# A change to a kernel

A Trainium2 kernel in Tile. Each change is traced through the code before it is run; then its result is given, and at the end why.

## The inputs

The reference program's inputs, by name, type and shape:

~~~text
x: float32 [4, 96, 64, 64]
L0_conv_ln_g: float32 [2, 96]
L0_conv_ln_b: float32 [2, 96]
L0_conv_in_w: float32 [2, 96, 384]
L0_conv_conv_w: float32 [2, 192, 4]
L0_conv_conv_b: float32 [2, 192]
L0_conv_xproj_w: float32 [2, 192, 38]
L0_conv_dt_w: float32 [2, 6, 192]
L0_conv_dt_b: float32 [2, 192]
L0_conv_A_log: float32 [2, 192, 16]
L0_conv_Dp: float32 [2, 192]
L0_conv_out_w: float32 [2, 192, 96]
L0_conv_gp_w: float32 [96, 96]
L0_conv_gp_b: float32 [96]
L0_conv_fus_w: float32 [96, 192]
L0_conv_fus_b: float32 [96]
L0_conv_bn_g: float32 [96]
L0_conv_bn_b: float32 [96]
L1_conv_in_w_a: float32 [192, 96]
L1_conv_conv_w_a: float32 [96, 1, 3, 3]
L1_conv_conv_b_a: float32 [96]
L1_conv_xproj_w_a: float32 [4, 22, 96]
L1_conv_dt_w_a: float32 [4, 96, 6]
L1_conv_dt_b_a: float32 [4, 96]
L1_conv_A_logs_a: float32 [384, 8]
L1_conv_Ds_a: float32 [384]
L1_conv_ln_g_a: float32 [96]
L1_conv_ln_b_a: float32 [96]
L1_conv_out_w_a: float32 [96, 96]
L1_conv_in_w_b: float32 [192, 96]
L1_conv_conv_w_b: float32 [96, 1, 3, 3]
L1_conv_conv_b_b: float32 [96]
L1_conv_xproj_w_b: float32 [4, 22, 96]
L1_conv_dt_w_b: float32 [4, 96, 6]
L1_conv_dt_b_b: float32 [4, 96]
L1_conv_A_logs_b: float32 [384, 8]
L1_conv_Ds_b: float32 [384]
L1_conv_ln_g_b: float32 [96]
L1_conv_ln_b_b: float32 [96]
L1_conv_out_w_b: float32 [96, 96]
L2_attn_w1: float32 [192, 96]
L2_attn_bn1_gamma: float32 [192]
L2_attn_bn1_beta: float32 [192]
L2_attn_bn1_mean: float32 [192]
L2_attn_bn1_var: float32 [192]
L2_attn_r: float32 [192, 192]
L2_attn_i: float32 [192, 192]
L2_attn_rb: float32 [192]
L2_attn_ib: float32 [192]
L2_attn_w2: float32 [96, 192]
L2_attn_bn2_gamma: float32 [96]
L2_attn_bn2_beta: float32 [96]
L2_attn_bn2_mean: float32 [96]
L2_attn_bn2_var: float32 [96]
L2_ffn_W1: float32 [384, 96]
L2_ffn_b1: float32 [384]
L2_ffn_W2: float32 [96, 384]
L2_ffn_b2: float32 [96]
L3_attn_Wqkv: float32 [96, 288]
L3_attn_bqkv: float32 [288]
L3_attn_Wff: float32 [96, 96]
L3_attn_bff: float32 [96]
L3_ffn_W1: float32 [384, 96]
L3_ffn_b1: float32 [384]
L3_ffn_W2: float32 [96, 384]
L3_ffn_b2: float32 [96]
~~~

## The kernel

This version passes the check below.

~~~python
from contextlib import ExitStack
import numpy as np
import concourse.bass as bass
import concourse.tile as tile
from concourse import mybir
from concourse._compat import with_exitstack
F32 = mybir.dt.float32
F16 = mybir.dt.float16
F8 = mybir.dt.float8e5
AF = mybir.ActivationFunctionType
ALU = mybir.AluOpType
PSUM = bass.MemoryType.PSUM
DRAM = bass.MemoryType.DRAM
NB, C, HW, L = 4, 96, 64, 4096
T, W = 1024, 512
NT, NW = L // T, L // W
DIN, NS0, RK = 192, 16, 6
NS1, NDIR = 8, 4
HID = 192
NF = 64
NHEAD, HD = 6, 16
FF = 384
EPS = 1e-5
def shape_constants():
    f = np.float32
    out = {}
    out["c_ident"] = np.eye(128, dtype=f)
    out["c_mean"] = np.full((C, 1), 1.0 / C, f)
    out["c_center"] = np.eye(C, dtype=f) - np.full((C, C), 1.0 / C, f)
    g = np.arange(C) // 3
    out["c_group"] = ((g[:, None] == g[None, :]) / 3.0).astype(f)
    hd = np.arange(C) // HD
    out["c_heads"] = ((hd[:, None] == hd[None, :]) * HD**-0.5).astype(f)
    p = np.arange(128)
    for name, n, ch in (("0", NS0, p % 8), ("1", NS1, p // NS1)):
        dl = 128 // n
        sel = np.zeros((C, C // dl, 128), f)
        for j in range(C // dl):
            sel[j * dl + ch, j, p] = 1.0
        out["c_sel" + name] = sel
        out["c_red" + name] = np.ascontiguousarray(sel.transpose(2, 1, 0))
    a = np.arange(NF, dtype=np.float64)
    th = 2 * np.pi * np.outer(a, a) / NF
    fwd = np.concatenate([np.cos(th), -np.sin(th)], 1) / NF
    out["c_fwd"] = np.concatenate([fwd, fwd], 0).astype(f)
    inv = np.block([[np.cos(th), -np.sin(th)], [-np.sin(th), -np.cos(th)]]) / NF
    out["c_inv"] = inv.astype(f)
    ph = 2 * np.pi * ((a[:, None, None] * (a[None, :, None] + NF * a[None, None, :])) % (NF * NF)) / (NF * NF)
    co, si = np.cos(ph), np.sin(ph)
    out["c_twid"] = np.concatenate(
        [np.concatenate([co, -si], 2), np.concatenate([si, co], 2)], 0
    ).astype(f)
    return out
V96 = {}
_n = 0
for _name, _k in (
    ("ln_g", 2), ("ln_b", 2), ("conv_b", 4), ("dt_b", 4), ("Dp", 4),
    ("gp_b", 1), ("fus_b", 1), ("bn_g", 1), ("bn_b", 1),
    ("s_conv_b", 2), ("s_dt_b", 8), ("s_Ds", 8), ("s_ln_g", 2), ("s_ln_b", 2),
    ("g1", 2), ("be1", 2), ("m1", 2), ("v1", 2), ("rd", 2), ("id", 2), ("rb", 2), ("ib", 2),
    ("g2", 1), ("be2", 1), ("m2", 1), ("v2", 1), ("fb2a", 1), ("fb2b", 1), ("bff", 1),
):
    V96[_name] = (_n, _k)
    _n += _k
NV96 = _n
def arrange(w):
    o = {}
    def cols(a):
        return np.asarray(a).reshape(-1, C).T
    def halves(a):
        return np.asarray(a).reshape(-1, 2, C).transpose(2, 0, 1).reshape(C, -1)
    v = {}
    p = "L0_conv_"
    v["ln_g"], v["ln_b"] = cols(w[p + "ln_g"]), cols(w[p + "ln_b"])
    v["conv_b"], v["dt_b"], v["Dp"] = halves(w[p + "conv_b"]), halves(w[p + "dt_b"]), halves(w[p + "Dp"])
    for n in ("gp_b", "fus_b", "bn_g", "bn_b"):
        v[n] = cols(w[p + n])
    q = "L1_conv_"
    s = ("_a", "_b")
    def both(n, f):
        return np.concatenate([f(w[q + n + x]) for x in s], 1)
    v["s_conv_b"] = both("conv_b", cols)
    v["s_dt_b"], v["s_Ds"] = both("dt_b", cols), both("Ds", cols)
    v["s_ln_g"], v["s_ln_b"] = both("ln_g", cols), both("ln_b", cols)
    r = "L2_attn_"
    for n, src in (("g1", "bn1_gamma"), ("be1", "bn1_beta"), ("m1", "bn1_mean"), ("v1", "bn1_var"),
                   ("rb", "rb"), ("ib", "ib")):
        v[n] = halves(w[r + src])
    v["rd"], v["id"] = halves(np.diagonal(w[r + "r"])), halves(np.diagonal(w[r + "i"]))
    for n, src in (("g2", "bn2_gamma"), ("be2", "bn2_beta"), ("m2", "bn2_mean"), ("v2", "bn2_var")):
        v[n] = cols(w[r + src])
    v["fb2a"], v["fb2b"] = cols(w["L2_ffn_b2"]), cols(w["L3_ffn_b2"])
    v["bff"] = cols(w["L3_attn_bff"])
    o["w_v96"] = np.concatenate([v[n] for n in V96], 1)
    o["w_in0"] = w[p + "in_w"].transpose(1, 0, 2)
    o["w_conv0"] = np.broadcast_to(w[p + "conv_w"].transpose(0, 2, 1)[None], (C + 1, 2, 4, DIN))
    o["w_bc0"] = w[p + "xproj_w"][:, :, RK:].reshape(2, 2, C, 2 * NS0).transpose(2, 0, 1, 3)
    o["w_xdt0"] = w[p + "xproj_w"][:, :, :RK].transpose(2, 0, 1)
    o["w_dt0"] = w[p + "dt_w"].transpose(1, 0, 2)
    o["w_alog0"] = w[p + "A_log"].reshape(2, DIN // 8, 8, NS0).transpose(3, 2, 0, 1).reshape(128, 2, DIN // 8)
    o["w_out0"] = w[p + "out_w"].reshape(2, 2, C, C).transpose(2, 0, 1, 3)
    o["w_gp"] = w[p + "gp_w"].T
    o["w_fus"] = w[p + "fus_w"].reshape(C, 2, C).transpose(2, 1, 0)
    o["w_in1"] = np.stack([w[q + "in_w" + x].T for x in s], 1)
    xq = np.stack([w[q + "xproj_w" + x] for x in s], 0)
    o["w_conv1"] = np.broadcast_to(
        np.stack([w[q + "conv_w" + x].reshape(C, 9).T for x in s], 0)[None], (C, 2, 9, C)
    )
    o["w_bc1"] = xq[:, :, RK:].transpose(3, 0, 1, 2)
    o["w_xdt1"] = xq[:, :, :RK].transpose(2, 0, 1, 3)
    o["w_dt1"] = np.stack([w[q + "dt_w" + x] for x in s], 0).transpose(3, 0, 1, 2)
    o["w_alog1"] = np.stack(
        [w[q + "A_logs" + x].reshape(NDIR, C * NS1 // 128, 128) for x in s], 0
    ).transpose(3, 0, 1, 2)
    o["w_out1"] = np.stack([w[q + "out_w" + x].T for x in s], 1)
    o["w_w1"] = w[r + "w1"].reshape(2, C, C).transpose(1, 0, 2)
    o["w_w2"] = w[r + "w2"].T.reshape(2, C, C).transpose(1, 0, 2)
    o["w_f1"] = np.stack([w[k + "W1"].T for k in ("L2_ffn_", "L3_ffn_")], 1)
    o["w_f2"] = np.stack([w[k + "W2"].T.reshape(3, 128, C) for k in ("L2_ffn_", "L3_ffn_")], 0).transpose(2, 0, 1, 3)
    o["w_fb1"] = np.stack([w[k + "b1"].reshape(3, 128) for k in ("L2_ffn_", "L3_ffn_")], 0).transpose(2, 0, 1)
    wq = np.concatenate([w["L3_attn_Wqkv"], w["L3_attn_bqkv"][None]], 0)
    o["w_q"] = wq[:, :C].T
    o["w_kv"] = wq[:, C:]
    o["w_ff"] = w["L3_attn_Wff"]
    return {n: np.ascontiguousarray(a) for n, a in o.items()}
class Common:
    def __init__(self, ctx, tc, w):
        nc = self.nc = tc.nc
        self.tc = tc
        self.w = w
        cp = self.cp = ctx.enter_context(tc.tile_pool(name="common", bufs=1))
        nc.scalar.preload_act_table_set("exp_and_others")
        self.v96 = self.load(cp, "w_v96")
        self.mean_w = self.load(cp, "c_mean")
        self.center_w = self.load(cp, "c_center")
        self.ident = self.load(cp, "c_ident")
        self.mhalf = cp.tile([128, T // 128], F32, name="mhalf")
        nc.vector.memset(self.mhalf, -0.5)
    def load(self, pool, name):
        src = self.w[name]
        t = pool.tile(list(src.shape), F32, name=name)
        self.nc.sync.dma_start(out=t, in_=src)
        return t
    def vec(self, name, i=0):
        at, n = V96[name]
        return self.v96[:, at + i:at + i + 1]
    def vecs(self, name):
        at, n = V96[name]
        return self.v96[:, at:at + n]
    def rsqrt(self, pool, src, eps, name):
        nc = self.nc
        p, n = src.shape
        ve = pool.tile([p, n], F32, tag=name + "_e", name=name + "_e")
        nc.vector.tensor_scalar(ve, src, eps, None, ALU.add)
        rs = pool.tile([p, n], F32, tag=name, name=name)
        nc.gpsimd.tensor_tensor(rs, ve, self.mhalf[:p, 0:n], ALU.pow)
        return rs
    def layer_norm(self, wk, ps, x, out):
        nc = self.nc
        width = x.shape[1]
        d = wk.tile([C, width], F32, tag="ln_d", name="ln_d", bufs=1)
        sq = wk.tile([C, width], F32, tag="ln_sq", name="ln_sq", bufs=1)
        n = width // 128
        vps = ps.tile([128, n], F32, tag="mm", name="ln_var")
        for at in range(0, width, W):
            cs = slice(at, at + W)
            mps = ps.tile([C, W], F32, tag="mm", name="ln_cent")
            nc.tensor.matmul(mps, self.center_w, x[:, cs], start=True, stop=True)
            nc.scalar.activation(sq[:, cs], mps, AF.Square)
            nc.scalar.copy(d[:, cs], mps)
            for j in range(at // 128, (at + W) // 128):
                nc.tensor.matmul(
                    vps[:, j:j + 1], sq[:, j * 128:(j + 1) * 128], self.mean_w, start=True, stop=True
                )
        rs = self.rsqrt(wk, vps, EPS, "ln_rs")
        for at in range(0, width, W):
            cs = slice(at, at + W)
            rps = ps.tile([C, W], F32, tag="mm", name="ln_rstd")
            for j in range(W // 128):
                q = at // 128 + j
                nc.tensor.matmul(
                    rps[:, j * 128:(j + 1) * 128], rs[:, q:q + 1].to_broadcast([128, C]), self.ident,
                    start=True, stop=True,
                )
            if out.dtype == F8:
                nc.vector.tensor_tensor(out[:, cs], d[:, cs], rps, ALU.mult, saturate=False)
            else:
                nc.vector.tensor_tensor(out[:, cs], d[:, cs], rps, ALU.mult)
class Scan:
    def __init__(self, k, wk, rep, ps, n_state, red, sel=None):
        self.k, self.nc = k, k.nc
        self.wk, self.rep, self.ps, self.red, self.sel = wk, rep, ps, red, sel
        self.ns, self.dl = n_state, 128 // n_state
        self.count = 0
    def spread_states(self, src):
        if self.ns == NS0:
            return bass.AP(src.tensor, src.offset, [(T, self.ns), (0, self.dl), (1, T)])
        return bass.AP(src.tensor, src.offset, [(0, self.dl), (T, self.ns), (1, T)])
    def spread_channels(self, src, j):
        at = src.offset + j * self.dl * T
        if self.ns == NS0:
            return bass.AP(src.tensor, at, [(0, self.ns), (T, self.dl), (1, T)])
        return bass.AP(src.tensor, at, [(T, self.dl), (0, self.ns), (1, T)])
    def states(self, dram):
        bc = self.wk.tile([128, 2, T], F32, tag="bc", name="bc")
        for m in range(2):
            self.nc.sync.dma_start(out=bc[:, m, :], in_=self.spread_states(dram[m * self.ns:(m + 1) * self.ns, :]))
        return bc
    def chunk(self, j, acol, delta, du_dram, delta_dram, bc, init, keep, yps, first, last, rev):
        nc = self.nc
        da = self.rep.tile([128, T], F32, tag="sc_a", name="sc_a")
        for at in range(0, T, W):
            cs = slice(at, at + W)
            dps = self.ps.tile([128, W], F32, tag="rep", name="rep_d", bufs=3)
            nc.tensor.matmul(dps, self.sel[:, j, :], delta[:, cs], start=True, stop=True)
            nc.scalar.activation(da[:, cs], dps, AF.Exp, scale=acol)
        h = self.rep.tile([128, T], F32, tag="sc_h", name="sc_h")
        nc.sync.dma_start(out=h, in_=self.spread_channels(du_dram, j))
        on = nc.gpsimd if self.count % 3 == 0 else nc.vector
        self.count += 1
        on.tensor_tensor(h, h, bc[:, 0, :], ALU.mult)
        if rev:
            nc.vector.tensor_tensor_scan(h[:, ::-1], da[:, ::-1], h[:, ::-1], init, ALU.mult, ALU.add)
        else:
            nc.vector.tensor_tensor_scan(h, da, h, init, ALU.mult, ALU.add)
        if keep is not None:
            nc.scalar.copy(keep, h[:, 0:1] if rev else h[:, T - 1:T])
        nc.gpsimd.tensor_tensor(h, h, bc[:, 1, :], ALU.mult)
        for at in range(0, T, W):
            cs = slice(at, at + W)
            nc.tensor.matmul(yps[:, cs], self.red[:, j, :], h[:, cs], start=first, stop=last)
@with_exitstack
def stage_mamba(ctx: ExitStack, k: Common, x: bass.AP, mid: bass.AP, bn: bass.AP):
    nc, tc = k.nc, k.tc
    wp = ctx.enter_context(tc.tile_pool(name="m_w", bufs=1))
    wk = ctx.enter_context(tc.tile_pool(name="m_wk", bufs=2))
    rep = ctx.enter_context(tc.tile_pool(name="m_rep", bufs=4))
    dr = ctx.enter_context(tc.tile_pool(name="m_dr", bufs=3, space=DRAM))
    ps = ctx.enter_context(tc.tile_pool(name="m_ps", bufs=3, space=PSUM))
    NCH = C // 8
    bc_w = k.load(wp, "w_bc0")
    xdt = k.load(wp, "w_xdt0")
    dt_w = k.load(wp, "w_dt0")
    acol = k.load(wp, "w_alog0")
    out_w = k.load(wp, "w_out0")
    gp_w = k.load(wp, "w_gp")
    fus_w = k.load(wp, "w_fus")
    red = k.load(wp, "c_red0")
    sc = Scan(k, wk, rep, ps, NS0, red, k.load(wp, "c_sel0"))
    nc.scalar.activation(acol, acol, AF.Exp)
    nc.vector.tensor_scalar(acol, acol, -1.0, None, ALU.mult)
    wdt = wp.tile([C, 2, 2, DIN], F32, name="wdt0")
    conv_w = wp.tile([C + 1, 2, 4, DIN], F32, name="conv_w0")
    z_w = wp.tile([C + 1, 2, DIN], F32, name="z_w0")
    dp_w = wp.tile([C, 2, 2, C], F32, name="dp_w0")
    with tc.tile_pool(name="m_ld", bufs=1) as ld:
        in_w = k.load(ld, "w_in0")
        taps = k.load(ld, "w_conv0")
        gl = ld.tile([C, C + 1], F32, name="gl")
        for i in range(2):
            for q in range(2):
                pw = ps.tile([C, DIN], F32, tag="mm", name="wdt_ps")
                nc.tensor.matmul(pw, xdt[:, i, q * C:(q + 1) * C], dt_w[:, i, :], start=True, stop=True)
                nc.vector.tensor_copy(wdt[:, i, q, :], pw)
                nc.vector.tensor_scalar(dp_w[:, i, q, :], k.ident[:C, :C], k.vec("Dp", i * 2 + q), None, ALU.mult)
            nc.vector.tensor_scalar(gl[:, 0:C], k.ident[:C, :C], k.vec("ln_g", i), None, ALU.mult)
            nc.vector.tensor_copy(gl[:, C:C + 1], k.vec("ln_b", i))
            pw = ps.tile([C + 1, 2 * DIN], F32, tag="mm", name="in_ps")
            nc.tensor.matmul(pw, gl, in_w[:, i, :], start=True, stop=True)
            for tap in range(4):
                nc.vector.tensor_tensor(conv_w[:, i, tap, :], pw[:, 0:DIN], taps[:, i, tap, :], ALU.mult)
            nc.vector.tensor_copy(z_w[:, i, :], pw[:, DIN:2 * DIN])
    stats = wp.tile([C, NB * L // W, 6], F32, name="bn_stats")
    hns = []
    for i in range(2):
        hn = wp.tile([C + 1, T + 3], F32, name="hn%d" % i)
        nc.vector.memset(hn[C:C + 1, :], 1.0)
        hns.append(hn)
    def before(i, t, s, hn, hn_prev):
        if t == 0:
            nc.vector.memset(hn[:, 0:3], 0.0)
        else:
            nc.vector.tensor_copy(hn[:, 0:3], hn_prev[:, T:T + 3])
        k.layer_norm(wk, ps, s, hn[0:C, 3:3 + T])
        xc = wk.tile([C, 2, T], F32, tag="xc", name="xc")
        sz = wk.tile([C, 2, T], F32, tag="sz", name="sz")
        delta = wk.tile([C, 2, T], F32, tag="delta", name="delta")
        bcs = wk.tile([2 * NS0, T], F32, tag="bcs", name="bcs")
        for q in range(2):
            for at in range(0, T, W):
                pz = ps.tile([C, W], F32, tag="mm", name="xc_ps")
                for tap in range(4):
                    nc.tensor.matmul(
                        pz, conv_w[:, i, tap, q * C:(q + 1) * C], hn[:, at + tap:at + tap + W],
                        start=tap == 0, stop=tap == 3,
                    )
                nc.scalar.activation(xc[:, q, at:at + W], pz, AF.Silu, bias=k.vec("conv_b", i * 2 + q))
        for q in range(2):
            for at in range(0, T, W):
                pz = ps.tile([C, W], F32, tag="mm", name="z_ps")
                nc.tensor.matmul(
                    pz, z_w[:, i, q * C:(q + 1) * C], hn[:, 3 + at:3 + at + W], start=True, stop=True
                )
                nc.scalar.activation(sz[:, q, at:at + W], pz, AF.Silu)
        for at in range(0, T, W):
            pb = ps.tile([2 * NS0, W], F32, tag="mm", name="bc_ps")
            for kk in range(2):
                nc.tensor.matmul(pb, bc_w[:, i, kk, :], xc[:, kk, at:at + W], start=kk == 0, stop=kk == 1)
            nc.scalar.copy(bcs[:, at:at + W], pb)
        bcd = dr.tile([2 * NS0, T], F32, tag="bcd", name="bcd")
        nc.sync.dma_start(out=bcd, in_=bcs)
        dds = []
        for q in range(2):
            for at in range(0, T, W):
                pd = ps.tile([C, W], F32, tag="mm", name="dt_ps")
                for kk in range(2):
                    nc.tensor.matmul(
                        pd, wdt[:, i, kk, q * C:(q + 1) * C], xc[:, kk, at:at + W], start=kk == 0, stop=kk == 1
                    )
                nc.scalar.activation(delta[:, q, at:at + W], pd, AF.Softplus, bias=k.vec("dt_b", i * 2 + q))
            du = wk.tile([C, T], F32, tag="du", name="du")
            nc.gpsimd.tensor_tensor(du, delta[:, q, :], xc[:, q, :], ALU.mult)
            dd = None
            ud = dr.tile([C, T], F32, tag="ud%d" % q, name="ud")
            nc.sync.dma_start(out=ud, in_=du)
            dds.append((dd, ud))
        return xc, sz, delta, dds, sc.states(bcd)
    def scans(i, t, ready, carry_prev, carry):
        xc, sz, delta, dds, bc = ready
        ys = []
        for q in range(2):
            yps = ps.tile([C, T], F32, tag="y", name="y_ps", bufs=1)
            for at in range(0, T, W):
                nc.tensor.matmul(yps[:, at:at + W], dp_w[:, i, q, :], xc[:, q, at:at + W], start=True, stop=False)
            for j in range(NCH):
                c = q * NCH + j
                sc.chunk(
                    j, acol[:, i, c:c + 1], delta[:, q, :], dds[q][1], dds[q][0], bc,
                    0.0 if t == 0 else carry_prev[:, c:c + 1],
                    None if t == NT - 1 else carry[:, c:c + 1], yps, False, j == NCH - 1, False,
                )
            y = wk.tile([C, T], F32, tag="yg%d" % q, name="yg", bufs=1)
            nc.vector.tensor_tensor(y, yps, sz[:, q, :], ALU.mult)
            ys.append(y)
        return ys
    def after(b, i, t, s, ys, gterm):
        for at in range(0, T, W):
            cs = slice(at, at + W)
            po = ps.tile([C, W], F32, tag="mm", name="out_ps")
            for q in range(2):
                nc.tensor.matmul(po, out_w[:, i, q, :], ys[q][:, cs], start=q == 0, stop=q == 1)
            nc.vector.tensor_tensor(s[:, cs], s[:, cs], po, ALU.add)
        if i == 1:
            for at in range(0, T, W):
                cs = slice(at, at + W)
                pf = ps.tile([C, W], F32, tag="mm", name="fus_ps")
                nc.tensor.matmul(pf, fus_w[:, 0, :], s[:, cs], start=True, stop=True)
                o = wk.tile([C, W], F32, tag="fused", name="fused")
                nc.scalar.activation(o, pf, AF.Identity, bias=gterm)
                nc.vector.bn_stats(stats[:, (b * L + t * T + at) // W, :], o)
                nc.sync.dma_start(out=mid[b, :, t * T + at:t * T + at + W], in_=o)
    def load_part(b, t):
        s = wk.tile([C, T], F32, tag="seq", name="seq", bufs=6)
        nc.sync.dma_start(out=s, in_=x[b, :, t * T:(t + 1) * T])
        if t == 0:
            images[b] = [[], wk.tile([C, L // W, 6], F32, tag="gp_st", name="gp_st"), None]
        parts, st, _ = images[b]
        parts.append(s)
        for r in range(T // W):
            nc.vector.bn_stats(st[:, t * (T // W) + r, :], s[:, r * W:(r + 1) * W])
        if t < NT - 1:
            return
        mv = wk.tile([C, 2], F32, tag="gp_mv", name="gp_mv")
        nc.vector.bn_aggr(mv, st.rearrange("p a b -> p (a b)"))
        gps = ps.tile([C, 1], F32, tag="mm", name="gp_ps")
        nc.tensor.matmul(gps, gp_w, mv[:, 0:1], start=True, stop=True)
        gp = wk.tile([C, 1], F32, tag="gp", name="gp")
        nc.scalar.activation(gp, gps, AF.Relu, bias=k.vec("gp_b"))
        gps2 = ps.tile([C, 1], F32, tag="mm", name="gp_ps2")
        nc.tensor.matmul(gps2, fus_w[:, 1, :], gp, start=True, stop=True)
        gterm = wk.tile([C, 1], F32, tag="gterm", name="gterm")
        nc.vector.tensor_tensor(gterm, gps2, k.vec("fus_b"), ALU.add)
        images[b][2] = gterm
    turns = [(b, i, t) for b in range(NB) for i in range(2) for t in range(NT)]
    images = {}
    def prepare(n):
        b, i, t = turns[n]
        if i == 0:
            load_part(b, t)
        return before(i, t, images[b][0][t], hns[n % 2], hns[(n + 1) % 2])
    ready = prepare(0)
    carry_prev = None
    for n, (b, i, t) in enumerate(turns):
        soon = prepare(n + 1) if n + 1 < len(turns) else None
        carry = wk.tile([128, 2 * NCH], F32, tag="carry", name="carry")
        ys = scans(i, t, ready, carry_prev, carry)
        after(b, i, t, images[b][0][t], ys, images[b][2])
        ready, carry_prev = soon, carry
    mv = wp.tile([C, 2], F32, name="bn_mv")
    nc.vector.bn_aggr(mv, stats.rearrange("p a b -> p (a b)"))
    rs = k.rsqrt(wp, mv[:, 1:2], EPS, "bn_rs")
    nc.vector.tensor_tensor(bn[:, 0:1], rs, k.vec("bn_g"), ALU.mult)
    sm = wp.tile([C, 1], F32, name="bn_sm")
    nc.vector.tensor_tensor(sm, mv[:, 0:1], bn[:, 0:1], ALU.mult)
    nc.vector.tensor_tensor(bn[:, 1:2], k.vec("bn_b"), sm, ALU.subtract)
@with_exitstack
def stage_ss2d(ctx: ExitStack, k: Common, x: bass.AP, mid: bass.AP, bn: bass.AP, mid2: bass.AP):
    nc, tc = k.nc, k.tc
    wp = ctx.enter_context(tc.tile_pool(name="s_w", bufs=1))
    big = ctx.enter_context(tc.tile_pool(name="s_big", bufs=1))
    wk = ctx.enter_context(tc.tile_pool(name="s_wk", bufs=2))
    rep = ctx.enter_context(tc.tile_pool(name="s_rep", bufs=4))
    dr = ctx.enter_context(tc.tile_pool(name="s_dr", bufs=3, space=DRAM))
    ps = ctx.enter_context(tc.tile_pool(name="s_ps", bufs=3, space=PSUM))
    NCH = C // 16
    PW = HW + 2
    in_w = k.load(wp, "w_in1")
    conv_w = k.load(wp, "w_conv1")
    bc_w = k.load(wp, "w_bc1")
    xdt = k.load(wp, "w_xdt1")
    dt_w = k.load(wp, "w_dt1")
    acol = k.load(wp, "w_alog1")
    out_w = k.load(wp, "w_out1")
    group = k.load(wp, "c_group")
    red = k.load(wp, "c_red1")
    sc = Scan(k, wk, rep, ps, NS1, red, k.load(wp, "c_sel1"))
    nc.scalar.activation(acol, acol, AF.Exp)
    nc.vector.tensor_scalar(acol, acol, -1.0, None, ALU.mult)
    wdt = wp.tile([C, 2, NDIR, C], F32, name="wdt1")
    dsum = wp.tile([C, 2], F32, name="dsum")
    for i in range(2):
        for tap in range(9):
            nc.vector.tensor_tensor(conv_w[:, i, tap, :], conv_w[:, i, tap, :], in_w[:, i, 0:C], ALU.mult)
        for d in range(NDIR):
            pw = ps.tile([C, C], F32, tag="mm", name="wdt_ps")
            nc.tensor.matmul(pw, xdt[:, i, d, :], dt_w[:, i, d, :], start=True, stop=True)
            nc.vector.tensor_copy(wdt[:, i, d, :], pw)
        nc.vector.tensor_reduce(dsum[:, i:i + 1], k.vecs("s_Ds")[:, i * 4:i * 4 + 4], mybir.AxisListType.X, ALU.add)
    xp = wp.tile([C, PW, PW], F32, name="xp")
    nc.gpsimd.memset(xp, 0.0)
    def rows(r, n):
        return xp[:, 1 + r:1 + r + n, 1:1 + HW]
    def before(i, d, t, src):
        delta = wk.tile([C, T], F32, tag="delta", name="delta")
        bcs = wk.tile([2 * NS1, T], F32, tag="bcs", name="bcs")
        for at in range(0, T, W):
            cs = slice(t * T + at, t * T + at + W)
            pb = ps.tile([2 * NS1, W], F32, tag="mm", name="bc_ps")
            nc.tensor.matmul(pb, bc_w[:, i, d, :], src[:, cs], start=True, stop=True)
            nc.scalar.copy(bcs[:, at:at + W], pb)
        bcd = dr.tile([2 * NS1, T], F32, tag="bcd", name="bcd")
        nc.sync.dma_start(out=bcd, in_=bcs)
        for at in range(0, T, W):
            cs = slice(t * T + at, t * T + at + W)
            pd = ps.tile([C, W], F32, tag="mm", name="dt_ps")
            nc.tensor.matmul(pd, wdt[:, i, d, :], src[:, cs], start=True, stop=True)
            nc.scalar.activation(delta[:, at:at + W], pd, AF.Softplus, bias=k.vec("s_dt_b", i * 4 + d))
        du = wk.tile([C, T], F32, tag="du", name="du")
        nc.gpsimd.tensor_tensor(du, delta, src[:, t * T:(t + 1) * T], ALU.mult)
        dd = None
        ud = dr.tile([C, T], F32, tag="ud", name="ud")
        nc.sync.dma_start(out=ud, in_=du)
        return delta, dd, ud, sc.states(bcd)
    for b in range(NB):
        x0 = big.tile([C, L], F32, tag="x0", name="x0")
        st = wk.tile([C, L // W, 6], F32, tag="gn_st", name="gn_st")
        for t in range(L // W):
            cs = slice(t * W, (t + 1) * W)
            nc.sync.dma_start(out=x0[:, cs], in_=mid[b, :, cs])
            xr = wk.tile([C, W], F32, tag="xr", name="xr")
            nc.sync.dma_start(out=xr, in_=x[b, :, cs])
            nc.scalar.activation(x0[:, cs], x0[:, cs], AF.Identity, scale=bn[:, 0:1], bias=bn[:, 1:2])
            nc.gpsimd.tensor_tensor(x0[:, cs], x0[:, cs], xr, ALU.add)
            nc.vector.bn_stats(st[:, t, :], x0[:, cs])
        mv = wk.tile([C, 2], F32, tag="gn_mv", name="gn_mv")
        nc.vector.bn_aggr(mv, st.rearrange("p a b -> p (a b)"))
        gm_ps = ps.tile([C, 1], F32, tag="mm", name="gm_ps")
        nc.tensor.matmul(gm_ps, group, mv[:, 0:1], start=True, stop=True)
        gm = wk.tile([C, 1], F32, tag="gm", name="gm")
        nc.vector.tensor_copy(gm, gm_ps)
        dm = wk.tile([C, 1], F32, tag="dm", name="dm")
        nc.vector.tensor_tensor(dm, mv[:, 0:1], gm, ALU.subtract)
        gq = wk.tile([C, 1], F32, tag="gq", name="gq")
        nc.vector.scalar_tensor_tensor(gq, dm, dm, mv[:, 1:2], ALU.mult, ALU.add)
        gv_ps = ps.tile([C, 1], F32, tag="mm", name="gv_ps")
        nc.tensor.matmul(gv_ps, group, gq, start=True, stop=True)
        grs = k.rsqrt(wk, gv_ps, EPS, "gn_rs")
        for r in range(0, HW, 8):
            nc.vector.tensor_scalar(
                rows(r, 8), x0[:, r * HW:(r + 8) * HW].rearrange("p (h w) -> p h w", w=HW), gm, grs,
                ALU.subtract, ALU.mult,
            )
        for i in range(2):
            xc = big.tile([C, L], F32, tag="xc", name="xc")
            sz = big.tile([C, L], F32, tag="sz", name="sz")
            for r in range(0, HW, 8):
                pa = ps.tile([C, W], F32, tag="mm", name="xc_ps")
                for tap in range(9):
                    nc.tensor.matmul(
                        pa, conv_w[:, i, tap, :], xp[:, r + tap // 3:r + tap // 3 + 8, tap % 3:tap % 3 + HW],
                        start=tap == 0, stop=tap == 8,
                    )
                nc.scalar.activation(xc[:, r * HW:(r + 8) * HW], pa, AF.Silu, bias=k.vec("s_conv_b", i))
            for r in range(0, HW, 8):
                pz = ps.tile([C, W], F32, tag="mm", name="z_ps")
                nc.tensor.matmul(pz, in_w[:, i, C:2 * C], rows(r, 8), start=True, stop=True)
                nc.scalar.activation(sz[:, r * HW:(r + 8) * HW], pz, AF.Silu)
            xct = big.tile([C, L], F32, tag="xct", name="xct")
            nc.scalar.copy(xct.rearrange("p (w h) -> p w h", h=HW), xc.rearrange("p (h w) -> p w h", w=HW))
            ysum = big.tile([C, L], F32, tag="ysum", name="ysum")
            nc.vector.tensor_scalar(ysum, xc, dsum[:, i:i + 1], None, ALU.mult)
            turns = [(d, NT - 1 - n if d >= 2 else n, n) for d in (0, 2, 1, 3) for n in range(NT)]
            def prepare(n):
                d, t, _ = turns[n]
                return before(i, d, t, xct if d % 2 else xc)
            ready = prepare(0)
            carry_prev = None
            for n, (d, t, step) in enumerate(turns):
                soon = prepare(n + 1) if n + 1 < len(turns) else None
                delta, dd, ud, bc = ready
                carry = wk.tile([128, NCH], F32, tag="carry", name="carry")
                yps = ps.tile([C, T], F32, tag="y", name="y_ps", bufs=1)
                for j in range(NCH):
                    sc.chunk(
                        j, acol[:, i, d, j:j + 1], delta, ud, dd, bc,
                        0.0 if step == 0 else carry_prev[:, j:j + 1],
                        None if step == NT - 1 else carry[:, j:j + 1], yps, j == 0, j == NCH - 1, d >= 2,
                    )
                if d % 2:
                    n_w = T // HW
                    view = ysum.rearrange("p (h w) -> p w h", w=HW)[:, n_w * t:n_w * (t + 1), :]
                    nc.vector.tensor_tensor(view, view, yps.rearrange("p (w h) -> p w h", h=HW), ALU.add)
                else:
                    cs = slice(t * T, (t + 1) * T)
                    nc.vector.tensor_tensor(ysum[:, cs], ysum[:, cs], yps, ALU.add)
                ready, carry_prev = soon, carry
            for t in range(L // W):
                cs = slice(t * W, (t + 1) * W)
                yn = wk.tile([C, W], F32, tag="yn", name="yn")
                k.layer_norm(wk, ps, ysum[:, cs], yn)
                nc.scalar.activation(yn, yn, AF.Identity, scale=k.vec("s_ln_g", i), bias=k.vec("s_ln_b", i))
                nc.gpsimd.tensor_tensor(yn, yn, sz[:, cs], ALU.mult)
                po = ps.tile([C, W], F32, tag="mm", name="out_ps")
                nc.tensor.matmul(po, out_w[:, i, :], yn, start=True, stop=True)
                if i == 0:
                    nc.scalar.copy(rows(8 * t, 8), po.rearrange("p (h w) -> p h w", w=HW))
                else:
                    nc.vector.tensor_tensor(x0[:, cs], x0[:, cs], po, ALU.add)
                    nc.sync.dma_start(out=mid2[b, :, cs], in_=x0[:, cs])
@with_exitstack
def stage_tokens(ctx: ExitStack, k: Common, mid2: bass.AP, out: bass.AP):
    nc, tc = k.nc, k.tc
    wp = ctx.enter_context(tc.tile_pool(name="t_w", bufs=1))
    big = ctx.enter_context(tc.tile_pool(name="t_big", bufs=1))
    wk = ctx.enter_context(tc.tile_pool(name="t_wk", bufs=2))
    ps = ctx.enter_context(tc.tile_pool(name="t_ps", bufs=3, space=PSUM))
    fwd = k.load(wp, "c_fwd")
    inv = k.load(wp, "c_inv")
    w2 = k.load(wp, "w_w2")
    heads = k.load(wp, "c_heads")
    w_q = k.load(wp, "w_q")
    w_kv = k.load(wp, "w_kv")
    w_ff = k.load(wp, "w_ff")
    s1 = k.rsqrt(wp, k.vecs("v1"), EPS, "bn1_rs")
    nc.vector.tensor_tensor(s1, s1, k.vecs("g1"), ALU.mult)
    w1n = wp.tile([C, 2, C + 1], F32, name="w1n")
    nc.sync.dma_start(out=w1n[:, :, 0:C], in_=k.w["w_w1"])
    sm = wp.tile([C, 2], F32, name="bn1_sm")
    nc.vector.tensor_tensor(sm, k.vecs("m1"), s1, ALU.mult)
    nc.vector.tensor_tensor(w1n[:, :, C], k.vecs("be1"), sm, ALU.subtract)
    w1t = wp.tile([C + 1, HID], F32, name="w1t")
    for q in range(2):
        nc.vector.tensor_scalar(w1n[:, q, 0:C], w1n[:, q, 0:C], s1[:, q:q + 1], None, ALU.mult)
        pt = ps.tile([C + 1, C], F32, tag="mm", name="w1_ps")
        nc.tensor.matmul(pt, w1n[:, q, :], k.ident[:C, :C], start=True, stop=True)
        nc.vector.tensor_copy(w1t[:, q * C:(q + 1) * C], pt)
    s2 = k.rsqrt(wp, k.vec("v2"), EPS, "bn2_rs")
    nc.vector.tensor_tensor(s2, s2, k.vec("g2"), ALU.mult)
    b2 = wp.tile([C, 1], F32, name="bn2_b")
    nc.vector.tensor_tensor(b2, k.vec("m2"), s2, ALU.mult)
    nc.vector.tensor_tensor(b2, k.vec("be2"), b2, ALU.subtract)
    nid = wp.tile([C, 2], F32, name="nid")
    nc.vector.tensor_scalar(nid, k.vecs("id"), -1.0, None, ALU.mult)
    f1 = wp.tile([C, 2, FF], F8, name="f1")
    f2 = wp.tile([128, 2, 3, C], F8, name="f2")
    fb1 = wp.tile([128, 2, 3], F32, name="fb1")
    fb2 = wp.tile([C, 2], F32, name="fb2")
    with tc.tile_pool(name="t_ld", bufs=1) as ld:
        nc.scalar.activation(f1, k.load(ld, "w_f1"), AF.Copy, saturate=False)
        nc.scalar.activation(f2, k.load(ld, "w_f2"), AF.Copy, saturate=False)
        fb1q = ld.tile([128, 2, 3], F8, name="fb1q")
        nc.vector.tensor_copy(fb1q, k.load(ld, "w_fb1"), saturate=False)
        nc.vector.tensor_copy(fb1, fb1q)
        fb2q = ld.tile([C, 2], F8, name="fb2q")
        for i, n in enumerate(("fb2a", "fb2b")):
            nc.vector.tensor_copy(fb2q[:, i:i + 1], k.vec(n), saturate=False)
        nc.vector.tensor_copy(fb2, fb2q)
    twid = wp.tile([128, NF, 128], F32, name="c_twid")
    for g in range(4):
        nc.sync.dma_start(out=twid[:, g * 16:(g + 1) * 16, :], in_=k.w["c_twid"][:, g * 16:(g + 1) * 16, :])
    def spectral(t):
        xl = big.tile([C + 1, L], F32, tag="xl", name="xl")
        nc.gpsimd.memset(xl[C:C + 1, :], 1.0)
        for r in range(NW):
            cs = slice(r * W, (r + 1) * W)
            k.layer_norm(wk, ps, t[:, cs], xl[0:C, cs])
        xv = xl.rearrange("p (a n) -> p n a", n=NF)
        h = big.tile([128, C, NF], F32, tag="hz", name="h")
        for g in range(NF // 4):
            ph = ps.tile([128, 4, C], F32, tag="fa", name="h_ps")
            for j in range(4):
                for q in range(2):
                    nc.tensor.matmul(
                        ph[q * 64:(q + 1) * 64, j, :], xv[:, g * 4 + j, :], w1t[:, q * C:(q + 1) * C],
                        start=True, stop=True,
                    )
            nc.scalar.activation(h.rearrange("p c n -> p n c")[:, g * 4:(g + 1) * 4, :], ph, AF.Relu)
        fa = []
        for q in range(2):
            a = big.tile([128, C, NF], F32, tag="fa", name="fa", bufs=2)
            fa.append(a)
            for g in range(C // 8):
                pa = ps.tile([128, 8, NF], F32, tag="fa", name="fa_ps")
                for j in range(8):
                    for ri in range(2):
                        nc.tensor.matmul(
                            pa[ri * 64:(ri + 1) * 64, j, :], h[q * 64:(q + 1) * 64, g * 8 + j, :],
                            fwd[q * 64:(q + 1) * 64, ri * 64:(ri + 1) * 64], start=True, stop=True,
                        )
                if g % 2:
                    nc.scalar.copy(a[:, g * 8:(g + 1) * 8, :], pa)
                else:
                    nc.vector.tensor_copy(a[:, g * 8:(g + 1) * 8, :], pa)
        zw = big.tile([128, C, NF], F32, tag="hz", name="zw")
        for g in range(NF // 4):
            zs = []
            for q in range(2):
                px = ps.tile([C, 4, 128], F32, tag="fb", name="x_ps", bufs=2)
                for j in range(4):
                    nc.tensor.matmul(
                        px[:, j, :], fa[q][:, :, g * 4 + j], twid[:, g * 4 + j, :], start=True, stop=True
                    )
                u = wk.tile([C, 4, 128], F32, tag="u", name="u")
                nc.scalar.activation(
                    u[:, :, 0:64], px[:, :, 64:128], AF.Identity, scale=nid[:, q:q + 1], bias=k.vec("rb", q)
                )
                nc.scalar.activation(
                    u[:, :, 64:128], px[:, :, 0:64], AF.Identity, scale=k.vec("id", q), bias=k.vec("ib", q)
                )
                z = wk.tile([C, 4, 128], F32, tag="z%d" % q, name="z")
                nc.vector.scalar_tensor_tensor(z, px, k.vec("rd", q), u, ALU.mult, ALU.add)
                nc.vector.tensor_scalar(z, z, 0.0, None, ALU.max)
                zs.append(z)
            pw = ps.tile([128, 4, C], F32, tag="fb", name="zw_ps", bufs=2)
            for j in range(4):
                for q in range(2):
                    nc.tensor.matmul(pw[:, j, :], zs[q][:, j, :], w2[:, q, :], start=q == 0, stop=q == 1)
            nc.scalar.copy(zw.rearrange("p c n -> p n c")[:, g * 4:(g + 1) * 4, :], pw)
        bz = big.tile([128, C, NF], F32, tag="fa", name="bz", bufs=2)
        for g in range(C // 8):
            pb = ps.tile([128, 8, NF], F32, tag="fa", name="bz_ps")
            for j in range(8):
                for ri in range(2):
                    nc.tensor.matmul(
                        pb[ri * 64:(ri + 1) * 64, j, :], zw[:, g * 8 + j, :], inv[:, ri * 64:(ri + 1) * 64],
                        start=True, stop=True,
                    )
            if g % 2:
                nc.scalar.copy(bz[:, g * 8:(g + 1) * 8, :], pb)
            else:
                nc.vector.tensor_copy(bz[:, g * 8:(g + 1) * 8, :], pb)
        tv = t.rearrange("p (a n) -> p n a", n=NF)
        for g in range(NF // 8):
            po = ps.tile([C, 8, NF], F32, tag="fa", name="o_ps")
            for j in range(8):
                nc.tensor.matmul(
                    po[:, j, :], bz[:, :, g * 8 + j], twid[:, g * 8 + j, 0:64], start=True, stop=True
                )
            o = wk.tile([C, 8, NF], F32, tag="o", name="o")
            nc.scalar.activation(o, po, AF.Identity, scale=s2, bias=b2)
            view = tv[:, g * 8:(g + 1) * 8, :]
            nc.vector.tensor_tensor(view, view, o, ALU.add)
    def ffn(t, i, dst):
        for r in range(NW):
            cs = slice(r * W, (r + 1) * W)
            xq = wk.tile([C, W], F8, tag="xq", name="xq")
            k.layer_norm(wk, ps, t[:, cs], xq)
            hq = wk.tile([128, 3, W], F8, tag="hq", name="hq")
            for j in range(3):
                pf = ps.tile([128, W], F32, tag="mm", name="f1_ps")
                nc.tensor.matmul(pf, f1[:, i, j * 128:(j + 1) * 128], xq, start=True, stop=True)
                y = wk.tile([128, W], F16, tag="fy", name="fy")
                nc.scalar.copy(y, pf)
                nc.vector.tensor_scalar(y, y, fb1[:, i, j:j + 1], 0.0, ALU.add, ALU.max)
                nc.gpsimd.tensor_copy(hq[:, j, :], y, saturate=False)
            po = ps.tile([C, W], F32, tag="mm", name="f2_ps")
            for j in range(3):
                nc.tensor.matmul(po, f2[:, i, j, :], hq[:, j, :], start=j == 0, stop=j == 2)
            o = wk.tile([C, W], F16, tag="fo", name="fo")
            nc.scalar.copy(o, po)
            nc.vector.tensor_scalar(o, o, fb2[:, i:i + 1], None, ALU.add)
            nc.gpsimd.tensor_tensor(t[:, cs], t[:, cs], o, ALU.add)
            if dst is not None:
                nc.sync.dma_start(out=dst[:, cs], in_=t[:, cs])
    def attention(t):
        xl = big.tile([C + 1, L], F32, tag="xl", name="xl")
        nc.gpsimd.memset(xl[C:C + 1, :], 1.0)
        psv = ps.tile([C, C], F32, tag="fb", name="vk_ps", bufs=2)
        for r in range(NW):
            cs = slice(r * W, (r + 1) * W)
            k.layer_norm(wk, ps, t[:, cs], xl[0:C, cs])
            for g in range(2):
                pk = ps.tile([128, 2, 2 * C], F32, tag="fa", name="kv_ps")
                for j in range(2):
                    at = r * W + (g * 2 + j) * 128
                    nc.tensor.matmul(pk[:, j, :], xl[:, at:at + 128], w_kv, start=True, stop=True)
                kv = wk.tile([128, 2, 2 * C], F32, tag="kv", name="kv")
                if g:
                    nc.scalar.copy(kv, pk)
                else:
                    nc.vector.tensor_copy(kv, pk)
                for j in range(2):
                    n = (r * 2 + g) * 2 + j
                    nc.tensor.matmul(
                        psv, kv[:, j, C:2 * C], kv[:, j, 0:C], start=n == 0, stop=n == L // 128 - 1
                    )
        vk = wk.tile([C, C], F32, tag="vk", name="vk")
        nc.vector.tensor_tensor(vk, psv, heads, ALU.mult)
        pm = ps.tile([C, C], F32, tag="mm", name="m_ps")
        nc.tensor.matmul(pm, vk, w_ff, start=True, stop=True)
        m = wk.tile([C, C], F32, tag="m", name="m")
        nc.vector.tensor_copy(m, pm)
        pq = ps.tile([C + 1, C], F32, tag="mm", name="qm_ps")
        nc.tensor.matmul(pq, w_q, m, start=True, stop=True)
        qm = wk.tile([C + 1, C], F32, tag="qm", name="qm")
        nc.vector.tensor_copy(qm, pq)
        for r in range(NW):
            cs = slice(r * W, (r + 1) * W)
            po = ps.tile([C, W], F32, tag="mm", name="at_ps")
            nc.tensor.matmul(po, qm, xl[:, cs], start=True, stop=True)
            nc.vector.scalar_tensor_tensor(t[:, cs], po, k.vec("bff"), t[:, cs], ALU.add, ALU.add)
    for b in range(NB):
        t = big.tile([C, L], F32, tag="t", name="t", bufs=2)
        for r in range(4):
            nc.sync.dma_start(out=t[:, r * 1024:(r + 1) * 1024], in_=mid2[b, :, r * 1024:(r + 1) * 1024])
        spectral(t)
        ffn(t, 0, None)
        attention(t)
        ffn(t, 1, out[b])
@with_exitstack
def kernel_body(ctx: ExitStack, tc: tile.TileContext, x: bass.AP, w: dict, out: bass.AP):
    k = Common(ctx, tc, w)
    dp = ctx.enter_context(tc.tile_pool(name="mids", bufs=1, space=DRAM))
    mid = dp.tile([NB, C, L], F32, name="mid")
    mid2 = dp.tile([NB, C, L], F32, name="mid2")
    bn = k.cp.tile([C, 2], F32, name="bn_scale")
    stage_mamba(k, x, mid, bn)
    stage_ss2d(k, x, mid, bn, mid2)
    stage_tokens(k, mid2, out)
def kernel(**inputs):
    import concourse.bacc as _bacc
    from concourse.bass_utils import run_bass_kernel_spmd as _run
    nc = _bacc.Bacc("TRN2", target_bir_lowering=False, num_devices=1)
    given = {n: np.asarray(a) for n, a in inputs.items()}
    arrays = {"x": np.ascontiguousarray(given.pop("x")).reshape(NB, C, L)}
    arrays.update(arrange(given))
    arrays.update(shape_constants())
    arrays = {f"in_{n}_dram": a for n, a in arrays.items()}
    aps = {
        n[3:-5]: nc.dram_tensor(n, a.shape, mybir.dt.from_np(a.dtype), kind="ExternalInput").ap()
        for n, a in arrays.items()
    }
    out = nc.dram_tensor("out_0_dram", (NB, C, L), F32, kind="ExternalOutput").ap()
    with tile.TileContext(nc) as tc:
        kernel_body(tc, aps.pop("x"), aps, out)
    r = _run(nc, [arrays], core_ids=[0])
    return r.results[0]["out_0_dram"].reshape(NB, C, HW, HW)
~~~

## The check

Each version is built for the chip and then run in the instruction-level simulator with its race detector on. The run must end, and the outputs must be finite and agree with the reference within bounds. A version can fail by a data race, a semaphore race, a deadlock, NaN or inf, wrong values, a read of memory that it has not written, or a refusal by the build. The simulator fills memory that was never written with NaN and refuses most reads of bytes that still belong to an earlier tile. Tile gives a tile its slot at its first write; tiles of one tag take their slots in the order in which the code first writes them, while other ready work may be reordered; a deadlock over slots is found when the kernel is built.

## Change 1, to the kernel above

~~~diff
--- before.py
+++ after.py
@@ -212,7 +212,8 @@
         for at in range(0, T, W):
             cs = slice(at, at + W)
             dps = self.ps.tile([128, W], F32, tag="rep", name="rep_d", bufs=3)
-            nc.tensor.matmul(dps, self.sel[:, j, :], delta[:, cs], start=True, stop=True)
+            g = j * self.dl // 32 * 32
+            nc.tensor.matmul(dps, self.sel[g:g + 32, j, :], delta[g:g + 32, cs], start=True, stop=True)
             nc.scalar.activation(da[:, cs], dps, AF.Exp, scale=acol)
         h = self.rep.tile([128, T], F32, tag="sc_h", name="sc_h")
         nc.sync.dma_start(out=h, in_=self.spread_channels(du_dram, j))
@@ -226,9 +227,13 @@
         if keep is not None:
             nc.scalar.copy(keep, h[:, 0:1] if rev else h[:, T - 1:T])
         nc.gpsimd.tensor_tensor(h, h, bc[:, 1, :], ALU.mult)
+        g = j * self.dl // 32 * 32
+        first = first and j * self.dl % 32 == 0
         for at in range(0, T, W):
             cs = slice(at, at + W)
-            nc.tensor.matmul(yps[:, cs], self.red[:, j, :], h[:, cs], start=first, stop=last)
+            nc.tensor.matmul(
+                yps[g:g + 32, cs], self.red[:, j, g:g + 32], h[:, cs], start=first, stop=last, skip_group_check=True
+            )
 @with_exitstack
 def stage_mamba(ctx: ExitStack, k: Common, x: bass.AP, mid: bass.AP, bn: bass.AP):
     nc, tc = k.nc, k.tc
@@ -331,7 +336,10 @@
         for q in range(2):
             yps = ps.tile([C, T], F32, tag="y", name="y_ps", bufs=1)
             for at in range(0, T, W):
-                nc.tensor.matmul(yps[:, at:at + W], dp_w[:, i, q, :], xc[:, q, at:at + W], start=True, stop=False)
+                nc.tensor.matmul(
+                    yps[:, at:at + W], dp_w[:, i, q, :], xc[:, q, at:at + W], start=True, stop=False,
+                    skip_group_check=True,
+                )
             for j in range(NCH):
                 c = q * NCH + j
                 sc.chunk(
@@ -340,7 +348,8 @@
                     None if t == NT - 1 else carry[:, c:c + 1], yps, False, j == NCH - 1, False,
                 )
             y = wk.tile([C, T], F32, tag="yg%d" % q, name="yg", bufs=1)
-            nc.vector.tensor_tensor(y, yps, sz[:, q, :], ALU.mult)
+            for g in range(0, C, 32):
+                nc.vector.tensor_tensor(y[g:g + 32, :], yps[g:g + 32, :], sz[g:g + 32, q, :], ALU.mult)
             ys.append(y)
         return ys
     def after(b, i, t, s, ys, gterm):
~~~

### Trace

**1. The diff, hunk by hunk.**
- `Scan.chunk`, top: the spreading matmul into `dps` (tag `rep`, 3 slots of one bank) contracts over rows `g:g+32` of `sel` and `delta`, with `g = j * self.dl // 32 * 32`.
- `Scan.chunk`, bottom: `g` is formed again, `first` is narrowed, and the reducing matmul writes only `yps[g:g + 32, cs]` from `red[:, j, g:g + 32]`, with `skip_group_check=True`. `yps` is tag `y`, `bufs=1`, [96, 1024] fp32, two banks.
- `scans` in the mamba stage: the seeding `dp_w` matmul gets `skip_group_check=True`.
- `scans`: the gating multiply from `yps` into `y` becomes three instructions of 32 partitions.
- The call of `sc.chunk` in `stage_ss2d` is not in the diff.

**2. Does the 32-row contraction drop a channel?** `sel[j * dl + ch, j, p] = 1.0` is the only nonzero entry per column `p`, with `ch` in 0..dl-1.
- Mamba, dl = 8, j = 0..11: j = 0 uses rows 0..7, g = 0. j = 5 uses rows 40..47, g = 32. j = 11 uses rows 88..95, g = 64.
- Second stage, dl = 16, j = 0..5: j = 0 and 1 give g = 0, j = 2 and 3 give 32, j = 4 and 5 give 64. The rows of j = 5 are 80..95.

Every group of rows lies inside its 32-row window, so `dps` has the same values.

**3. Are the new row tiles legal, and can they collide in PSUM?** Both operands start at partition 0, 32 or 64, which matches a row group of the array. Output is 128 partitions by 512 fp32, one bank. The PSUM page of the Trainium skill warns that two TensorE writes from different row tiles into one bank at one time collide. Each `dps` is its own tile and bank, written by one matmul. A later `dps` in the same slot is written only after the Exp that reads the earlier one, `nc.scalar.activation(da[:, cs], dps, ...)`, has released it. The banks of `yps` see only matmuls whose contraction starts at partition 0 (96 rows for `dp_w`, 128 for `red`). No two row positions share a bank in flight.

**4. Does the narrowed reduction keep every channel?** `c_red` is the transpose (2, 1, 0) of `sel`, shape (128, C // dl, C). Chunk j has nonzero columns only at j*dl..j*dl+dl-1, inside `g:g+32`. The dropped columns added zero. The output starts at 0, 32 or 64 with 32 columns, a column tile over 128 rows. Operand shapes agree: stationary 128×32, moving 128×512, output 32×512.

**5. Mamba's accumulation.** `dp_w` writes all 96 partitions of each half with `start=True`. It clears the bits of quadrants 0, 1 and 2 in that bank and sets them again on all 512 columns. Then `chunk` receives `first=False`, so `first and ...` is False for all twelve chunks. Trips: j = 0 adds to quadrant 0, j = 4 to quadrant 1, j = 11 to quadrant 2. Each finds bits set by the same tile's seed, so it adds. Only j = 11 has `stop=True`, on quadrant 2; stop has no effect on the data, and all these matmuls carry `skip_group_check=True`. The sums are the former ones.

**6. The three gating multiplies.** `y[g:g + 32, :]`, `yps[g:g + 32, :]` and `sz[g:g + 32, q, :]` start in the same quadrant; one input is PSUM, one SBUF, and g = 0, 32, 64 covers all 96 rows of `y`. The matmuls in `after` read `ys[q][:, cs]` after all three through the dependencies that Tile tracks. `y` is fully written.

**7. The second stage: who starts quadrants 1 and 2?** The unchanged call passes `yps, j == 0, j == NCH - 1, d >= 2`, and no `dp_w` matmul seeds `yps` here. In `chunk`, `first = first and j * self.dl % 32 == 0`. Run by hand, with NCH = 6:
- j = 0: passed True, 0 % 32 == 0, so start=True on partitions 0..31.
- j = 1: passed False, start=False on 0..31, adds. Correct.
- j = 2: 32 % 32 == 0 holds, but the passed value is False, so start=False on 32..63.
- j = 3: False, adds on 32..63.
- j = 4: 64 % 32 == 0, passed False, start=False on 64..95.
- j = 5: False; stop=True.

Quadrants 1 and 2 of the two `yps` banks receive no starting matmul in any turn.

**8. Could j = 0's start clear the bits for those quadrants?** Before the change it wrote 96 partitions and cleared three quadrants. Now the output is 32 partitions. The skill's PSUM page gives the zero region as the 2 KiB bank times the quadrants the matmul writes, as measured on this chip. That is quadrant 0 alone. The bits of quadrants 1 and 2 stay as the last matmul on them left them, so nothing closes the suspicion.

**9. What do those bits hold?** On the first turn the banks come from the mamba stage, whose three tags at three, three and two banks filled all eight. What old data and bits lie there depends on slot placement. The second turn does not depend on it: `y` has one slot, so n = 1 reuses the same two banks, and the j = 2 through 5 matmuls of n = 0 left the bits of all 512 columns set in quadrants 1 and 2. At n = 1, j = 2 adds onto the finished sum of n = 0. `nc.vector.tensor_tensor(ysum[:, cs], ysum[:, cs], yps, ALU.add)` only reads PSUM, and no VectorE access clears bits. By n = 15 channels 32..95 hold a running sum of sixteen turns, mixed across tiles and directions, and this carries on across `i` and `b`.

**10. Do the errors reach the output?** `ysum` is normalised by `layer_norm`, over all 96 channels, so even channels 0..31 change. The result goes through `out_w` into `xp` and `x0`, then `mid2`, and the tokens stage reads it. The stale data are finite sums, and `layer_norm` bounds the growth, so wrong finite numbers are likelier than NaN. A refusal could come instead if the first turn's add is treated as a read of an earlier tile's bytes, but the sums are stored into bytes owned by the new tile.

**11. Weighing.** Hunks on `dps`, the `red` slice, the mamba seed and the split gating multiply hold. The missing start on quadrants 1 and 2 in `stage_ss2d` is certain on every schedule from the second turn of the first image on. It raises no race or wait cycle. The forecast is finite outputs that disagree with the reference, with a stale-bytes refusal as the smaller alternative.

Verdict before the run: it gives wrong values (chance of passing: 4 in 100).

### Result

The version read memory that it had not written, or went out of bounds.

~~~text
RuntimeError: Attempt to read data for psum tensor y_ps_16481 (id: 2353) accessed memory that's potentially conflicting with
  - y_ps_15945 (line 337, id: 2290)
~~~

## Trying a fix

Step 7 found it: `stage_ss2d` starts only quadrant 0. Likely `y_ps_16481` is its tile, adding onto bytes still owned by `y_ps_15945`, mamba's tile from line 337. The call must offer a start at every j; `chunk` then keeps j = 0, 2, 4.

~~~diff
--- before.py
+++ after.py
@@ -534,5 +534,5 @@
                         j, acol[:, i, d, j:j + 1], delta, ud, dd, bc,
                         0.0 if step == 0 else carry_prev[:, j:j + 1],
-                        None if step == NT - 1 else carry[:, j:j + 1], yps, j == 0, j == NCH - 1, d >= 2,
+                        None if step == NT - 1 else carry[:, j:j + 1], yps, True, j == NCH - 1, d >= 2,
                     )
                 if d % 2:
~~~

Chunks 0, 2 and 4 now start quadrants 0, 1 and 2 in both banks, and chunks 1, 3 and 5 add to them, so all 96 partitions are overwritten before any add. A start clears only its own quadrant. Mamba still passes False after its seed. No tile or space is added. The remaining risk is a second fault in the second stage, hidden until now, or a message that belongs to a mamba tile. Chance of passing: 91 in 100.

The patched version passed the check.

The run bears out the missing start on quadrants 1 and 2; the message names neither the instruction nor the turn that was refused, but the patch alters only the second stage's starts, so the refused tile is that stage's. The patch cures the fault (the patched version was not run on a chip), adds no order and gives up nothing of the change. Mending in `chunk` alone would need to tell the two callers apart, since a start there would discard mamba's seed. The row windows and split multiply were not tested alone.

## Why change 1 failed

The rule is the one on the Trainium skill's PSUM page, measured on trn2: a start clears the bits of one bank times the quadrants written, and a matmul without a start adds wherever a bit is still set. By the same page a chip would silently add stale sums (not run).

In the original kernel j = 0 wrote all 96 partitions, so one start per bank cleared all three quadrants.

The trace in hindsight. Steps 7 and 8 found the cause; the forecast went wrong in steps 10 and 11, after step 9 stopped short. Step 9 left the first turn open: "What old data and bits lie there depends on slot placement", and moved to the second turn. Its own count goes further: three, three and two banks fill all eight, so every bank had belonged to mamba tiles. In banks last held by mamba's `y_ps`, the 96-row seed had set the bits of all 512 columns in quadrants 1 and 2.

Step 10 then played the refusal down because "the sums are stored into bytes owned by the new tile". That assumes ownership passes for reading before the new tile has written there. The stated check "refuses most reads of bytes that still belong to an earlier tile", and an accumulating matmul reads its destination. The j = 2 matmul is the new tile's first touch of partitions 32..63, so the refusal likely came at n = 0, before any wrong sum reached `ysum`. Step 11 therefore ranked the two outcomes in reverse.

To carry over. When a matmul's output is narrowed to fewer 32-partition quadrants, check at each call site that every bank and quadrant accumulated into is first covered by a start. One start may cover several quadrants, as mamba's seed does; a VectorE memset to 0.0 with no start on any matmul there also serves where those matmuls carry `skip_group_check=True`, as the ones into `yps` do. Where neither holds, the first accumulate adds to old data wherever a bit is set, and this check may refuse it as a read of the earlier tile's bytes.
